# A change to a kernel

A Trainium2 kernel in Tile for eight cores. Each change is traced through the code before it is run; then its result is given, and at the end why.

## The inputs

From the reference program:

~~~python
kernel_name = 'mk_adj_resnorm_d4_adj_r2_ca4e2f'
~~~

The reference program's inputs, by name, type and shape, before any split over the cores:

~~~text
x: bfloat16 [1354, 256]
adj: bfloat16 [1354, 1354]
L0_gnn_weight: bfloat16 [256, 256]
L1_gnn_W_sa: bfloat16 [256, 256]
L1_gnn_a_sa: bfloat16 [1, 512]
L1_gnn_W_gcnb: bfloat16 [256, 256]
L1_gnn_b_gcnb: bfloat16 [256]
L1_gnn_Wa: bfloat16 [1, 512]
L1_gnn_ba: bfloat16 [1]
L1_gnn_Wb: bfloat16 [1, 512]
L1_gnn_bb: bfloat16 [1]
L2_gnn_W: bfloat16 [256, 256]
L2_gnn_b: bfloat16 [256]
L3_gnn_W_stack: bfloat16 [2, 256, 512]
~~~

## The kernel

This version passes the check below. Lines that stand in the diff are not repeated here, as marked.

~~~python
import numpy as np
import concourse.bass as bass
from concourse import mybir
from concourse.masks import make_identity
A = mybir.AluOpType
F = mybir.ActivationFunctionType
BF = mybir.dt.bfloat16
F32 = mybir.dt.float32
X = mybir.AxisListType.X
ET = mybir.EngineType
NK = 11
PB = 42
KB = 112
L = 128 + PB
TAIL = 1242
BIG = 1e30
EPS = 1e-5
COL = [128 * k for k in range(8)] + [1024, 1136, TAIL]
KP = [128] * 8 + [KB] * 3
TILES = ((0, 128), (1, PB))
BANKS = ((0, 3), (3, 6), (6, 8), (8, 11))
def input_shard_spec():
    return {}
def kernel(tc, ins, outs):
    nc = tc.nc
    V, S, G, PE, SP = nc.vector, nc.scalar, nc.gpsimd, nc.tensor, nc.sync
    x, adj, out = ins["x"], ins["adj"], outs[0]
    pid = SP.partition_id()
    vtab = np.ones((8, PB, 1), np.float32)
    for c in range(8):
        for r in range(14):
            if 14 * c + r < 6:
                vtab[c, 28 + r, 0] = 0.0
    vt_dram = nc.inline_tensor(vtab, name="own_valid")
    from contextlib import ExitStack
    with ExitStack() as es:
        cst = es.enter_context(tc.sbuf_pool(name="cst", bufs=1))
        wk = es.enter_context(tc.sbuf_pool(name="wk", bufs=2))
        psd = es.enter_context(tc.psum_pool(name="psd", bufs=1))
        pss = es.enter_context(tc.psum_pool(name="pss", bufs=7))
        def ct(shape, dt, name):
            return cst.tile(shape, dt, name=name)
        def ps(bf=False):
            if bf:
                return pss.tile([128, 1024], BF, name="ps")
            return pss.tile([128, 512], F32, name="ps")
        XA, XB, XTA, XTB = {}, {}, {}, {}
        for n in (1, 2):
            XA[n] = ct([128, 2, 8, 128], BF, f"xga{n}")
        for n in (3, 4, 5):
            XA[n] = ct([128, 8, 256], BF, f"xga{n}")
        for n in (1, 2, 3, 4, 5):
            XB[n] = ct([KB, 3, 256], BF, f"xgb{n}")
        for n in (3, 4):
            XTA[n] = ct([128, 2, 8, 128], BF, f"xtga{n}")
            XTB[n] = ct([128, 2, 3, KB], BF, f"xtgb{n}")
        srgA = ct([128, 8, 2], F32, "srgA")
        srgB = ct([KB, 3, 2], F32, "srgB")
        cdA = ct([128, 8], F32, "cdA")
        cdB = ct([PB, 8], F32, "cdB")
        shared = [t[:] for d in (XA, XB, XTA, XTB) for t in d.values()] + [srgA[:], srgB[:], cdA[:], cdB[:]]
        cc = es.enter_context(tc.collective(replica_groups=[list(range(8))], shared_outs=shared, sems=22))
        es.enter_context(tc.manual_schedule(engines={ET.PE, ET.Activation, ET.DVE, ET.Pool, ET.SP}))
        sems = iter(cc.sems)
        def bcast(dst, src, pat, rearrange=False):
            s = next(sems)
            kw = {"rearrange": pat} if rearrange else {"repeat": pat}
            inc = cc.remote_dma_broadcast_einops(dst, src, remote_sem=s, sizes={"r": 14} if "r)" in pat else None, **kw)
            cc.wait_inc(s, inc, acquire=[dst])
        w0 = ct([128, 2, 256], BF, "w0")
        xa = ct([128, NK, 256], BF, "xa")
        ar = ct([128, 1354], BF, "ar")
        br = ct([PB, 1354], BF, "br")
        x0 = ct([128, 2, 256], BF, "x0")
        adjv = adj[1024:1248, :].rearrange("(k c r) n -> c k r n", c=8, r=14)
        adjt = adj[TAIL:1354, :].rearrange("(c r) n -> c r n", r=14)
        xv = x[1024:1248, :].rearrange("(k c r) n -> c k r n", c=8, r=14)
        xt = x[TAIL:1354, :].rearrange("(c r) n -> c r n", r=14)
        S.preload_act_table_set("exp_and_others")
        S.dma_start(out=w0[:], in_=ins["L0_gnn_weight"].rearrange("(h p) f -> p h f", p=128))
        S.dma_start(out=xa[:, 0:4, :], in_=x[0:512, :].rearrange("(k p) f -> p k f", p=128))
        SP.dma_start(out=ar[:, 0:768], in_=adj[bass.ds(pid * 128, 128), 0:768])
# ... lines 83 to 91 stand in the diff
        ownv = ct([PB, 1], F32, "ownv")
        SP.dma_start(out=ownv[:], in_=vt_dram[bass.ds(pid, 1), :, :])
        zer = ct([128, 512], BF, "zer")
        V.memset(zer[:], 0.0)
        ident = ct([128, 128], BF, "ident")
        make_identity(nc, ident[:])
        adjT = ct([128, NK, L], BF, "adjT")
        V.memset(adjT[96:128, 8:11, :], 0.0)
        onesb = ct([128, 128], BF, "onesb")
        V.memset(onesb[:], 1.0)
        vones = ct([128, 2], BF, "vones")
        V.memset(vones[:], 1.0)
        V.memset(vones[0:6, 1:2], 0.0)
        epsc = ct([128, 1], F32, "epsc")
        V.memset(epsc[:], EPS)
        mhalf = ct([128, 1], F32, "mhalf")
        V.memset(mhalf[:], -0.5)
        srs = ct([128, 2], F32, "srs")
        V.memset(srs[:, 0:1], 1.0)
# ... lines 111 to 124 stand in the diff
        SP.dma_start(out=bias1[:, 257:258], in_=ins["L1_gnn_bb"][:].unsqueeze(0))
        w2 = ct([128, 2, 256], BF, "w2")
        SP.dma_start(out=w2[:], in_=ins["L2_gnn_W"].rearrange("(h p) f -> p h f", p=128))
        b2 = ct([128, 256], BF, "b2")
# ... lines 129 to 139 stand in the diff
        S.activation(sw[:], w0[:], F.Sign)
        for gi, (k0, k1) in enumerate(BANKS):
            pt = ps(True)
            Pk = KP[k0]
            for k in range(k0, k1):
                o = (k - k0) * L
                PE.transpose(pt[0:Pk, o:o + 128], ar[:, COL[k]:COL[k] + Pk], ident[:])
                PE.transpose(pt[0:Pk, o + 128:o + L], br[:, COL[k]:COL[k] + Pk], ident[0:PB, 0:PB])
            dst = adjT[0:Pk, k0:k1, :].rearrange("p k i -> p (k i)")
            n = (k1 - k0) * L
            if gi % 2 == 0:
# ... lines 151 to 156 stand in the diff
        bwT = ct([128, 2, 256], BF, "bwT")
        pt = ps(True)
        for h in range(2):
            for q in range(2):
                PE.transpose(pt[:, h * 256 + q * 128:h * 256 + q * 128 + 128], sw[:, q, h * 128:h * 128 + 128], ident[:])
        S.copy(bwT[:].rearrange("p h f -> p (h f)"), pt[:, 0:512])
        def aggmm(pt, h, k, lhs, mat):
            PE.matmul(pt[:, h * 256:h * 256 + L], lhsT=lhs, rhs=mat[0:KP[k], k, :],
                      start=(k == 0 and h == 0), stop=(k == NK - 1), skip_group_check=True)
        def evac2(pt, name):
            st = wk.tile([128, 2, L], BF, name=name)
            V.tensor_copy(st[:, 0, :], pt[:, 0:L])
            S.copy(st[:, 1, :], pt[:, 256:256 + L])
            return st
        def dense(st, t, w_of, n, extra=None):
            P = TILES[t][1]
            pt = ps()
            for h in range(2):
                PE.matmul(pt[0:P, 0:n], lhsT=st[:, h, 128 * t:128 * t + P], rhs=w_of(h),
                          start=(h == 0), stop=(h == 1 and extra is None), skip_group_check=True)
            if extra is not None:
                extra(pt, P, t)
            return pt
        def wt(shape, dt, name):
            return wk.tile(shape, dt, name=name)
        def ln_stats(y, t, P):
            st = wt([128, 6], F32, f"bst{t}")
            mv = wt([128, 2], F32, f"bmv{t}")
            V.bn_stats(st[0:P], y)
            return st, mv
        def ln_aggr(st, mv, t, P, pool):
            rs = wt([128, 1], F32, f"brs{t}")
            V.bn_aggr(mv[0:P], st[0:P])
            if pool:
                V.tensor_scalar(out=mv[0:P, 1:2], in0=mv[0:P, 1:2], scalar1=EPS, scalar2=None, op0=A.add)
                G.tensor_tensor(out=rs[0:P], in0=mv[0:P, 1:2], in1=mhalf[0:P], op=A.pow)
            else:
                S.activation(rs[0:P], mv[0:P, 1:2], F.Ln, bias=epsc[0:P])
                S.activation(rs[0:P], rs[0:P], F.Exp, scale=-0.5)
            return rs
        def ln_apply(y, mv, rs, P, dst):
            V.tensor_scalar(out=dst, in0=y, scalar1=mv[0:P, 0:1], scalar2=rs[0:P], op0=A.subtract, op1=A.mult)
        def tv(T, t, h):
            P = TILES[t][1]
            return T[:, 256 * t + h * P:256 * t + (h + 1) * P]
        def pe_T(xs, t):
            P = TILES[t][1]
            pt = ps(True)
            for h in range(2):
                PE.transpose(pt[:, h * P:h * P + P], xs[0:P, t, h * 128:h * 128 + 128], ident[0:P, 0:P])
            return pt
        wlr = ct([128, 2, 2], F32, "wlr")
        junk = ct([128, 256], F32, "junk")
        wlb = ct([128, 2, 128], BF, "wlb")
        wrb = ct([128, 2, 128], BF, "wrb")
        p0 = ps()
        for k in range(NK):
            for h in range(2):
                aggmm(p0, h, k, ba[0:KP[k], k, h * 128:h * 128 + 128], adjT)
        for s in (1, 0):
            for h in range(2):
                V.tensor_tensor_reduce(out=junk[:], in0=wsa[:, h, :], in1=abc[:, s * 256:s * 256 + 256],
# ... lines 219 to 224 stand in the diff
        wrr = ct([128, 256], F32, "wrr")
# ... lines 226 to 236 stand in the diff
        srr = ct([128, 2], F32, "srr")
        y = [wt([128, 256], F32, f"y{t}") for t in range(2)]
        def y_l0(t, P):
            V.scalar_tensor_tensor(out=y[t][0:P], in0=po[t][0:P, 0:256], scalar=0.0, in1=x0[0:P, t, :], op0=A.max, op1=A.add)
        def sr(t, P):
            V.tensor_tensor_reduce(out=junk[0:P], in0=x1[0:P, t, :], in1=wrr[0:P], op0=A.mult, op1=A.add,
                                   scale=1.0, scalar=0.0, accum_out=srr[0:P, t:t + 1])
            V.tensor_scalar(out=sro[0:P, t, :], in0=srs[0:P], scalar1=srr[0:P, t:t + 1], scalar2=None, op0=A.mult)
        y_l0(0, 128)
        stA, mvA = ln_stats(y[0][:], 0, 128)
# ... lines 247 to 288 stand in the diff
        for h in range(2):
            for k in range(8, NK):
                aggmm(pT, h, k, x1k(k, h), adjT)
        eT = ct([128, NK, L], BF, "eT")
        def extra1(pt, P, t):
            for h in range(2):
                PE.matmul(pt[0:P, 256:258], lhsT=tv(x1T, t, h), rhs=wab[:, 2 + h, :], start=False, stop=False, skip_group_check=True)
            PE.matmul(pt[0:P, 0:258], lhsT=onesb[0:1, 0:P], rhs=bias1[:], start=False, stop=True, skip_group_check=True)
        for k in range(NK):
            K = KP[k]
            u = wk.tile([128, L], F32, name="u", bufs=4)
            sg = srgA[:, k, :] if k < 8 else srgB[:, k - 8, :]
            V.scalar_tensor_tensor(out=u[0:K], in0=slb[0:K], scalar=sg[:, 0:1], in1=bigm[0:K, k, :], op0=A.add, op1=A.max)
            S.activation(eT[0:K, k, :], u[0:K], F.Exp, bias=sg[:, 1:2], scale=-0.99)
            if k == 7:
                Ts = wk.tile([128, 2, L], BF, name="aggs")
# ... lines 305 to 313 stand in the diff
        for t, P in TILES:
            th[t] = wt([128, 2], F32, f"th{t}")
            cab[t] = wt([128, 2], F32, f"cab{t}")
            zb[t] = wt([128, 256], F32, f"zb{t}")
            rr[t] = wt([128, 1], F32, f"rr{t}")
# ... lines 319 to 371 stand in the diff
            for g in range(2):
                pt = ps(True)
                for q in range(2):
                    for h in range(2):
# ... lines 376 to 385 stand in the diff
            for h in range(2):
                for q in range(2):
# ... lines 388 to 405 stand in the diff
        V.reciprocal(rcd[0:PB, 1:2], rcd[0:PB, 1:2])
        base = ct([128, 2, 256], F32, "base")
        for t, P in TILES:
# ... lines 409 to 415 stand in the diff
        def y_l2(t, P):
            V.scalar_tensor_tensor(out=y[t][0:P], in0=po[t][0:P, 0:256], scalar=rcd[0:P, t:t + 1], in1=base[0:P, t, :], op0=A.mult, op1=A.add)
        def emit_T(n, xs, xT, t):
            pt = pe_T(xs, t)
# ... lines 420 to 426 stand in the diff
                bcast(XTB[n][:], xT[:, 256:340].rearrange("p (h i) -> p h i", h=2), "R p h (k r) -> S p h k (R r)")
        def emit_N(n, xs):
            bcast(XA[n][:], xs[:, 0, :], "R p f -> S p R f")
            bcast(XB[n][:], xs[0:PB, 1, :], "R (k r) f -> S (R r) k f")
        y_l2(0, 128)
# ... lines 432 to 442 stand in the diff
        def gat(l, n, xs, xsT, between, emit):
            pq = ps()
            for g in range(2):
                for h in range(2):
                    for t, P in TILES:
                        PE.matmul(pq[:, g * 256 + 128 * t:g * 256 + 128 * t + P], lhsT=M[:, l, h, g * 128:g * 128 + 128], rhs=tv(xsT, t, h),
                                  start=(g == 0 and h == 0 and t == 0), stop=(h == 1), skip_group_check=True)
            qT = evac2(pq, "qT")
            between()
            sc = [ps() for _ in range(4)]
            def score(k, h):
                b = next(i for i, (k0, k1) in enumerate(BANKS) if k0 <= k < k1)
                o = (k - BANKS[b][0]) * L
                lhs = XTA[n][:, h, k, :] if k < 8 else XTB[n][:, h, k - 8, :]
                PE.matmul(sc[b][0:KP[k], o:o + L], lhsT=lhs, rhs=qT[:, h, :],
                          start=(h == 0 and k == BANKS[b][0]), stop=False, skip_group_check=True)
            for h in range(2):
                for k in range(8):
                    score(k, h)
            for h in range(2):
# ... lines 463 to 518 stand in the diff
                V.scalar_tensor_tensor(out=z[t][0:P], in0=po[t][0:P, 0:256], scalar=rS[0:P, t:t + 1], in1=xs[0:P, t, :], op0=A.mult, op1=A.add)
            emit(mkz, z)
        x4 = ct([128, 2, 256], BF, "x4")
        x4T = ct([128, 340], BF, "x4T")
# ... lines 523 to 529 stand in the diff
            mkz(1, PB)
            leaky(x4[0:PB, 1, :], z[1][0:PB])
            fill(2)
# ... lines 533 to 540 stand in the diff
            y = [wt([128, 256], F32, f"y{t}") for t in range(2)]
            def fin(t, P):
                mkz(t, P)
                leaky(y[t][0:P], z[t][0:P])
                V.tensor_tensor(out=y[t][0:P], in0=y[t][0:P], in1=x3[0:P, t, :], op=A.add)
                st, mv = ln_stats(y[t][0:P], t, P)
                return mv, ln_aggr(st, mv, t, P, False)
            mvA, rsA = fin(0, 128)
            mkz(1, PB)
            ln_apply(y[0][:], mvA, rsA, 128, x6[:, 0, :])
            bcast(XA[5][:], x6[:, 0, :], "R p f -> S p R f")
            leaky(y[1][0:PB], z[1][0:PB])
            V.tensor_tensor(out=y[1][0:PB], in0=y[1][0:PB], in1=x3[0:PB, 1, :], op=A.add)
            st, mvB = ln_stats(y[1][0:PB], 1, PB)
# ... lines 555 to 561 stand in the diff
~~~

## The check

Each version is built for the chip and then run in the instruction-level simulator with its race detector on. The run must end, and the outputs must be finite and agree with the reference within bounds. A version can fail by a data race, a semaphore race, a deadlock, NaN or inf, wrong values, a read of memory that it has not written, or a refusal by the build. The simulator fills memory that was never written with NaN and refuses most reads of bytes that still belong to an earlier tile. Tile gives a tile its slot at its first write; tiles of one tag take their slots in the order in which the code first writes them, while other ready work may be reordered; a deadlock over slots is found when the kernel is built. The race detector takes semaphore waits and drains, with what follows from them, as order. Queue order serves between TensorE's matmuls and transposes, except in the row-tile case below; on another engine it does not order a compute instruction's write after an earlier compute instruction's read, whatever the distance. It also counts as data races, when nothing orders them, two engines on one PSUM bank and 32-partition quadrant, reads included; two matmuls from different row tiles of one tiling mode into one bank and quadrant; and two Pool instructions in which different Q7 cores both read or both write the same 16 partitions, the cores being counted from each operand's start partition. A wait on an engine's compute instruction covers its earlier compute instructions. Most reads of SBUF or PSUM bytes last written under another tensor's name are refused, padding included.

## Change 1, to the kernel above

~~~diff
--- before.py
+++ after.py
@@ -83,9 +83,9 @@
         SP.dma_start(out=br[0:28, :], in_=adjv[bass.ds(pid, 1), :, :, :])
         SP.dma_start(out=br[28:42, :], in_=adjt[bass.ds(pid, 1), :, :])
         SP.dma_start(out=ar[:, 768:1354], in_=adj[bass.ds(pid * 128, 128), 768:1354])
-        S.dma_start(out=xa[:, 4:8, :], in_=x[512:1024, :].rearrange("(k p) f -> p k f", p=128))
-        S.dma_start(out=xa[0:KB, 8:10, :], in_=x[1024:1248, :].rearrange("(k p) f -> p k f", p=KB))
-        S.dma_start(out=xa[0:KB, 10, :], in_=x[TAIL:1354, :])
+        SP.dma_start(out=xa[:, 4:8, :], in_=x[512:1024, :].rearrange("(k p) f -> p k f", p=128))
+        SP.dma_start(out=xa[0:KB, 8:10, :], in_=x[1024:1248, :].rearrange("(k p) f -> p k f", p=KB))
+        SP.dma_start(out=xa[0:KB, 10, :], in_=x[TAIL:1354, :])
         SP.dma_start(out=x0[:, 0, :], in_=x[bass.ds(pid * 128, 128), :])
         SP.dma_start(out=x0[0:28, 1, :], in_=xv[bass.ds(pid, 1), :, :, :])
         SP.dma_start(out=x0[28:42, 1, :], in_=xt[bass.ds(pid, 1), :, :])
@@ -111,14 +111,9 @@
         V.memset(srs[:, 1:2], -0.01)
         rcd = ct([128, 2], F32, "rcd")
         wsa = ct([128, 2, 256], BF, "wsa")
-        G.dma_start(out=wsa[:], in_=ins["L1_gnn_W_sa"].rearrange("(h p) f -> p h f", p=128))
         abc = ct([128, 512], BF, "abc")
-        G.dma_start(out=abc[:], in_=ins["L1_gnn_a_sa"][:, :].broadcast_to([128, 512]))
         wb = ct([128, 2, 258], BF, "wb")
-        G.dma_start(out=wb[:, :, 0:256], in_=ins["L1_gnn_W_gcnb"].rearrange("(h p) f -> p h f", p=128))
         wab = ct([128, 4, 2], BF, "wab")
-        G.dma_start(out=wab[:, :, 0:1], in_=ins["L1_gnn_Wa"].rearrange("o (q p) -> p q o", p=128))
-        G.dma_start(out=wab[:, :, 1:2], in_=ins["L1_gnn_Wb"].rearrange("o (q p) -> p q o", p=128))
         bias1 = ct([1, 258], BF, "bias1")
         SP.dma_start(out=bias1[:, 0:256], in_=ins["L1_gnn_b_gcnb"][:].unsqueeze(0))
         SP.dma_start(out=bias1[:, 256:257], in_=ins["L1_gnn_ba"][:].unsqueeze(0))
@@ -129,11 +124,19 @@
         SP.dma_start(out=b2[:], in_=ins["L2_gnn_b"][:].unsqueeze(0).broadcast_to([128, 256]))
         w3 = ct([128, 2, 2, 512], BF, "w3")
         SP.dma_start(out=w3[:], in_=ins["L3_gnn_W_stack"].rearrange("l (h p) f -> p l h f", p=128))
+        onef = ct([1, 1], F32, "onef")
+        V.memset(onef[:], 1.0)
+        arm = ct([128, 1354], BF, "arm")
+        brm = ct([PB, 1354], BF, "brm")
+        bigm = ct([128, NK, L], BF, "bigm")
+        maskT = ct([128, NK, L], BF, "maskT")
+        G.tensor_scalar(out=arm[:], in0=ar[:], scalar1=0.0, scalar2=None, op0=A.not_equal)
+        G.tensor_scalar(out=brm[:], in0=br[:], scalar1=0.0, scalar2=ownv[:], op0=A.not_equal, op1=A.mult)
         dummy = psd.tile([128, 512], F32, name="dummy")
         def fill(n, N=512):
             for _ in range(n):
                 PE.matmul(dummy[:, 0:N], lhsT=zer[:, 0:128], rhs=zer[:, 0:N], start=True, stop=True, skip_group_check=True)
-        fill(8)
+        fill(10)
         ba = ct([128, NK, 256], BF, "ba")
         V.tensor_scalar(out=ba[:, 0:4, :], in0=xa[:, 0:4, :], scalar1=0.0, scalar2=None, op0=A.is_gt)
         sw = ct([128, 2, 256], BF, "sw")
@@ -151,6 +154,12 @@
                 V.tensor_copy(dst, pt[0:Pk, 0:n])
             else:
                 S.copy(dst, pt[0:Pk, 0:n])
+            if gi == 1:
+                S.dma_start(out=wsa[:], in_=ins["L1_gnn_W_sa"].rearrange("(h p) f -> p h f", p=128))
+                S.dma_start(out=abc[:], in_=ins["L1_gnn_a_sa"][:, :].broadcast_to([128, 512]))
+                S.dma_start(out=wb[:, :, 0:256], in_=ins["L1_gnn_W_gcnb"].rearrange("(h p) f -> p h f", p=128))
+                S.dma_start(out=wab[:, :, 0:1], in_=ins["L1_gnn_Wa"].rearrange("o (q p) -> p q o", p=128))
+                S.dma_start(out=wab[:, :, 1:2], in_=ins["L1_gnn_Wb"].rearrange("o (q p) -> p q o", p=128))
         V.memset(adjT[0:6, 10, :], 0.0)
         V.tensor_scalar(out=ba[:, 4:8, :], in0=xa[:, 4:8, :], scalar1=0.0, scalar2=None, op0=A.is_gt)
         V.tensor_scalar(out=ba[0:KB, 8:11, :], in0=xa[0:KB, 8:11, :], scalar1=0.0, scalar2=None, op0=A.is_gt)
@@ -219,6 +228,7 @@
                                        op0=A.mult, op1=A.add, scale=1.0, scalar=0.0, accum_out=wlr[:, h, s:s + 1])
         for h in range(2):
             V.tensor_scalar(out=wrb[:, h, :], in0=ident[:], scalar1=wlr[:, h, 1:2], scalar2=None, op0=A.mult)
+        V.tensor_scalar(out=bigm[:], in0=adjT[:], scalar1=0.0, scalar2=BIG, op0=A.is_equal, op1=A.mult)
         pwr = ps()
         for h in range(2):
             PE.matmul(pwr[:, h * 128:h * 128 + 128], lhsT=onesb[:], rhs=wrb[:, h, :], start=(h == 0), stop=True, skip_group_check=True)
@@ -226,11 +236,12 @@
         t0 = evac2(p0, "aggs")
         po = [dense(t0, t, lambda h: bwT[:, h, :], 256) for t in range(2)]
         S.copy(wrr[:], pwr[:, 0:256])
-        fill(7)
-        arm = ct([128, 1354], BF, "arm")
-        brm = ct([PB, 1354], BF, "brm")
-        bigm = ct([128, NK, L], BF, "bigm")
-        maskT = ct([128, NK, L], BF, "maskT")
+        pC = ps()
+        for k in range(NK):
+            PE.matmul(pC[0:KP[k], k:k + 1], lhsT=arm[:, COL[k]:COL[k] + KP[k]], rhs=onesb[:, 0:1], start=(k == 0), stop=False, skip_group_check=True)
+        for k in range(NK):
+            PE.matmul(pC[0:KP[k], k:k + 1], lhsT=brm[:, COL[k]:COL[k] + KP[k]], rhs=onesb[0:PB, 0:1], start=False, stop=True, skip_group_check=True)
+        cds = ct([128, NK], F32, "cds")
         x1 = ct([128, 2, 256], BF, "x1")
         x1T = ct([128, 340], BF, "x1T")
         sro = ct([128, 2, 2], F32, "sro")
@@ -247,42 +258,42 @@
         rsA = ln_aggr(stA, mvA, 0, 128, True)
         y_l0(1, PB)
         stB, mvB = ln_stats(y[1][0:PB], 1, PB)
+        rsB = ln_aggr(stB, mvB, 1, PB, True)
         ln_apply(y[0][:], mvA, rsA, 128, x1[:, 0, :])
-        rsB = ln_aggr(stB, mvB, 1, PB, True)
-        for h in range(2):
-            bcast(XA[1][:, h], x1[:, 0, h * 128:h * 128 + 128], "R p f -> S p R f")
-            if h == 0:
-                sr(0, 128)
-                bcast(srgA[:], sro[:, 0, :], "R p f -> S p R f")
+        bcast(XA[1][:, 0], x1[:, 0, 0:128], "R p f -> S p R f")
+        bcast(XA[1][:, 1], x1[:, 0, 128:256], "R p f -> S p R f")
         pt = pe_T(x1, 0)
         S.copy(x1T[:, 0:256], pt[:, 0:256])
+        for h in range(2):
+            V.tensor_scalar(out=wlb[:, h, :], in0=onesb[:], scalar1=wlr[:, h, 0:1], scalar2=None, op0=A.mult)
         ln_apply(y[1][0:PB], mvB, rsB, PB, x1[0:PB, 1, :])
-        bcast(XB[1][:], x1[0:PB, 1, :], "R (k r) f -> S (R r) k f")
-        for h in range(2):
-            V.tensor_scalar(out=wlb[:, h, :], in0=onesb[:], scalar1=wlr[:, h, 0:1], scalar2=None, op0=A.mult)
-        sr(1, PB)
-        bcast(srgB[:], sro[0:PB, 1, :], "R (k r) f -> S (R r) k f")
         fill(2)
         pt = pe_T(x1, 1)
         S.copy(x1T[:, 256:340], pt[:, 0:84])
-        V.tensor_scalar(out=bigm[:], in0=adjT[:], scalar1=0.0, scalar2=BIG, op0=A.is_equal, op1=A.mult)
+        sr(0, 128)
+        bcast(srgA[:], sro[:, 0, :], "R p f -> S p R f")
+        bcast(XB[1][:], x1[0:PB, 1, :], "R (k r) f -> S (R r) k f")
+        sr(1, PB)
+        bcast(srgB[:], sro[0:PB, 1, :], "R (k r) f -> S (R r) k f")
         slb = ct([128, L], F32, "slb")
         psl = ps()
         for h in range(2):
             for t, P in TILES:
                 PE.matmul(psl[:, 128 * t:128 * t + P], lhsT=wlb[:, h, :], rhs=tv(x1T, t, h), start=(h == 0 and t == 0), stop=(h == 1), skip_group_check=True)
-        for h in range(2):
-            for t, P in TILES:
-                PE.matmul(psl[0:P, 256 + t:257 + t], lhsT=tv(x1T, t, h), rhs=wlb[:, h, 0:1], start=False, stop=(h == 1), skip_group_check=True)
         S.copy(slb[:], psl[:, 0:L])
-        eg = ct([128, 2], F32, "eg")
-        for t, P in TILES:
-            S.activation(eg[0:P, t:t + 1], psl[0:P, 256 + t:257 + t], F.Exp, scale=0.01)
+        eg = ct([1, L], F32, "eg")
+        S.activation(eg[:], slb[0:1, :], F.Exp, scale=0.01)
+        S.copy(cds[:, 0:8], pC[:, 0:8])
+        S.copy(cds[0:KB, 8:11], pC[0:KB, 8:11])
+        bcast(cdA[:], cds[:, 0:8], "R p S -> S p R", rearrange=True)
+        bcast(cdB[:], cds[0:KB, 8:11], "R (S r) k -> S (k r) R", rearrange=True)
         V.tensor_copy(wb[:, :, 256:258], wab[:, 0:2, :])
+        fill(1)
         def x1k(k, h):
             return XA[1][:, h, k, :] if k < 8 else XB[1][:, k - 8, h * 128:h * 128 + 128]
         pT = ps()
         pU = ps()
+        pR = ps()
         for h in range(2):
             for k in range(8):
                 aggmm(pT, h, k, x1k(k, h), adjT)
@@ -305,9 +316,7 @@
                 V.tensor_copy(Ts[:], pT[:, :].rearrange("p (h f) -> p h f", h=2)[:, :, 0:L])
             for h in range(2):
                 aggmm(pU, h, k, x1k(k, h), eT)
-            for t, P in TILES:
-                PE.matmul(pU[0:P, 440 + t:441 + t], lhsT=eT[0:K, k, 128 * t:128 * t + P], rhs=onesb[0:K, 0:1],
-                          start=False, stop=(k == NK - 1), skip_group_check=True)
+            PE.matmul(pR[0:1, 0:L], lhsT=onesb[0:K, 0:1], rhs=eT[0:K, k, :], start=(k == 0), stop=(k == NK - 1), skip_group_check=True)
             if k == 8:
                 pBt = [dense(Ts, t, lambda h: wb[:, h, :], 258, extra1) for t in range(2)]
         th, cab, zb, rr = {}, {}, {}, {}
@@ -319,53 +328,20 @@
             S.activation(th[t][0:P], pBt[t][0:P, 256:258], F.Tanh, scale=0.5)
             V.tensor_scalar(out=cab[t][0:P, 1:2], in0=th[t][0:P, 1:2], scalar1=1.0, scalar2=None, op0=A.add)
         V.tensor_scalar(out=maskT[:], in0=adjT[:], scalar1=0.0, scalar2=None, op0=A.not_equal)
+        Rrow = ct([1, L], F32, "Rrow")
+        V.scalar_tensor_tensor(out=Rrow[:], in0=eg[:], scalar=EPS, in1=pR[0:1, 0:L], op0=A.mult, op1=A.add)
         Us = evac2(pU, "aggs2")
+        def row_to_cols(pt, row, c0):
+            for t, P in TILES:
+                PE.matmul(pt[0:P, c0 + t:c0 + t + 1], lhsT=row[0:1, 128 * t:128 * t + P], rhs=onef[:], start=(c0 == 0 and t == 0), stop=True, skip_group_check=True)
+        pRc = ps()
+        row_to_cols(pRc, Rrow, 0)
         x2 = ct([128, 2, 256], BF, "x2")
         pAt = [dense(Us, t, lambda h: wsa[:, h, :], 256) for t in range(2)]
         for t, P in TILES:
-            V.scalar_tensor_tensor(out=rr[t][0:P], in0=eg[0:P, t:t + 1], scalar=EPS, in1=pU[0:P, 440 + t:441 + t], op0=A.mult, op1=A.add)
-            V.reciprocal(rr[t][0:P], rr[t][0:P])
+            V.reciprocal(rr[t][0:P], pRc[0:P, t:t + 1])
             V.scalar_tensor_tensor(out=cab[t][0:P, 0:1], in0=th[t][0:P, 0:1], scalar=1.0, in1=rr[t][0:P], op0=A.add, op1=A.mult)
             S.activation(zb[t][0:P], pBt[t][0:P, 0:256], F.Copy, scale=cab[t][0:P, 1:2])
-        pD = ps()
-        for k in range(NK):
-            for t, P in TILES:
-                PE.matmul(pD[0:P, t:t + 1], lhsT=maskT[0:KP[k], k, 128 * t:128 * t + P], rhs=onesb[0:KP[k], 0:1],
-                          start=(k == 0 and t == 0), stop=(k == NK - 1), skip_group_check=True)
-        fill(6)
-        y = [wt([128, 256], F32, f"y{t}") for t in range(2)]
-        tz = [wt([128, 256], F32, f"tz{t}") for t in range(2)]
-        def z_l1(t, P):
-            V.scalar_tensor_tensor(out=zb[t][0:P], in0=pAt[t][0:P, 0:256], scalar=cab[t][0:P, 0:1], in1=zb[t][0:P], op0=A.mult, op1=A.add)
-            S.activation(tz[t][0:P], zb[t][0:P], F.Tanh, scale=0.25)
-        def y_l1(t, P):
-            V.scalar_tensor_tensor(out=y[t][0:P], in0=tz[t][0:P], scalar=0.5, in1=x1[0:P, t, :], op0=A.mult, op1=A.add)
-        z_l1(0, 128)
-        z_l1(1, PB)
-        y_l1(0, 128)
-        stA, mvA = ln_stats(y[0][:], 0, 128)
-        rsA = ln_aggr(stA, mvA, 0, 128, True)
-        y_l1(1, PB)
-        stB, mvB = ln_stats(y[1][0:PB], 1, PB)
-        ln_apply(y[0][:], mvA, rsA, 128, x2[:, 0, :])
-        rsB = ln_aggr(stB, mvB, 1, PB, True)
-        for h in range(2):
-            bcast(XA[2][:, h], x2[:, 0, h * 128:h * 128 + 128], "R p f -> S p R f")
-        S.preload_act_table_set("natural_log_exp_and_others")
-        V.tensor_scalar(out=arm[:], in0=ar[:], scalar1=0.0, scalar2=None, op0=A.not_equal)
-        ln_apply(y[1][0:PB], mvB, rsB, PB, x2[0:PB, 1, :])
-        bcast(XB[2][:], x2[0:PB, 1, :], "R (k r) f -> S (R r) k f")
-        V.tensor_scalar(out=brm[:], in0=br[:], scalar1=0.0, scalar2=ownv[:], op0=A.not_equal, op1=A.mult)
-        pC = ps()
-        for k in range(NK):
-            PE.matmul(pC[0:KP[k], k:k + 1], lhsT=arm[:, COL[k]:COL[k] + KP[k]], rhs=onesb[:, 0:1], start=(k == 0), stop=False, skip_group_check=True)
-        for k in range(NK):
-            PE.matmul(pC[0:KP[k], k:k + 1], lhsT=brm[:, COL[k]:COL[k] + KP[k]], rhs=onesb[0:PB, 0:1], start=False, stop=True, skip_group_check=True)
-        cds = ct([128, NK], F32, "cds")
-        V.tensor_copy(cds[:, 0:8], pC[:, 0:8])
-        V.tensor_copy(cds[0:KB, 8:11], pC[0:KB, 8:11])
-        bcast(cdA[:], cds[:, 0:8], "R p S -> S p R", rearrange=True)
-        bcast(cdB[:], cds[0:KB, 8:11], "R (S r) k -> S (k r) R", rearrange=True)
         M = ct([128, 2, 2, 256], BF, "M")
         def m_T(l):
             wT = wt([128, 4, 256], BF, "wT")
@@ -376,10 +352,7 @@
                         PE.transpose(pt[:, q * 256 + h * 128:q * 256 + h * 128 + 128],
                                      w3[:, l, h, (2 * g + q) * 128:(2 * g + q) * 128 + 128], ident[:])
                 dst = wT[:, 2 * g:2 * g + 2, :].rearrange("p a b -> p (a b)")
-                if g == 0:
-                    S.copy(dst, pt[:, 0:512])
-                else:
-                    V.tensor_copy(dst, pt[:, 0:512])
+                S.copy(dst, pt[:, 0:512])
             return wT
         def m_mm(l, wT):
             pt = ps()
@@ -388,18 +361,40 @@
                     PE.matmul(pt[:, h * 256:h * 256 + 256], lhsT=wT[:, q, h * 128:h * 128 + 128], rhs=wT[:, 2 + q, :],
                               start=(h == 0 and q == 0), stop=(q == 1), skip_group_check=True)
             S.copy(M[:, l].rearrange("p a b -> p (a b)"), pt[:])
-        m_mm(0, m_T(0))
+        pDr = ps()
+        for k in range(NK):
+            PE.matmul(pDr[0:1, 0:L], lhsT=onesb[0:KP[k], 0:1], rhs=maskT[0:KP[k], k, :], start=(k == 0), stop=(k == NK - 1), skip_group_check=True)
+        Drow = ct([1, L], F32, "Drow")
+        pD = ps()
+        y = [wt([128, 256], F32, f"y{t}") for t in range(2)]
+        tz = [wt([128, 256], F32, f"tz{t}") for t in range(2)]
+        def z_l1(t, P):
+            V.scalar_tensor_tensor(out=zb[t][0:P], in0=pAt[t][0:P, 0:256], scalar=cab[t][0:P, 0:1], in1=zb[t][0:P], op0=A.mult, op1=A.add)
+            S.activation(tz[t][0:P], zb[t][0:P], F.Tanh, scale=0.25)
+        def y_l1(t, P):
+            V.scalar_tensor_tensor(out=y[t][0:P], in0=tz[t][0:P], scalar=0.5, in1=x1[0:P, t, :], op0=A.mult, op1=A.add)
+        z_l1(0, 128)
+        z_l1(1, PB)
+        S.copy(Drow[:], pDr[0:1, 0:L])
+        row_to_cols(pD, Drow, 0)
+        wT0 = m_T(0)
+        fill(4)
+        y_l1(0, 128)
+        stA, mvA = ln_stats(y[0][:], 0, 128)
+        rsA = ln_aggr(stA, mvA, 0, 128, True)
+        y_l1(1, PB)
+        stB, mvB = ln_stats(y[1][0:PB], 1, PB)
+        ln_apply(y[0][:], mvA, rsA, 128, x2[:, 0, :])
+        rsB = ln_aggr(stB, mvB, 1, PB, True)
+        for h in range(2):
+            bcast(XA[2][:, h], x2[:, 0, h * 128:h * 128 + 128], "R p f -> S p R f")
+        S.preload_act_table_set("natural_log_exp_and_others")
+        ln_apply(y[1][0:PB], mvB, rsB, PB, x2[0:PB, 1, :])
+        bcast(XB[2][:], x2[0:PB, 1, :], "R (k r) f -> S (R r) k f")
+        m_mm(0, wT0)
+        m_mm(1, m_T(1))
         def x2k(k, h):
             return XA[2][:, h, k, :] if k < 8 else XB[2][:, k - 8, h * 128:h * 128 + 128]
-        pY = ps()
-        for h in range(2):
-            for k in range(8):
-                aggmm(pY, h, k, x2k(k, h), maskT)
-        for h in range(2):
-            for k in range(8, NK):
-                aggmm(pY, h, k, x2k(k, h), maskT)
-        Ys = evac2(pY, "aggs")
-        po = [dense(Ys, t, lambda h: w2[:, h, :], 256) for t in range(2)]
         V.tensor_reduce(out=rcd[:, 0:1], in_=cdA[:], axis=X, op=A.add)
         V.tensor_reduce(out=rcd[0:PB, 1:2], in_=cdB[:], axis=X, op=A.add)
         V.reciprocal(rcd[:, 0:1], rcd[:, 0:1])
@@ -409,7 +404,16 @@
             dd = wt([128, 1], F32, f"dd{t}")
             V.tensor_tensor(out=dd[0:P], in0=rcd[0:P, t:t + 1], in1=pD[0:P, t:t + 1], op=A.mult)
             V.scalar_tensor_tensor(out=base[0:P, t, :], in0=b2[0:P], scalar=dd[0:P], in1=x2[0:P, t, :], op0=A.mult, op1=A.add)
-        fill(8)
+        pY = ps()
+        for h in range(2):
+            for k in range(8):
+                aggmm(pY, h, k, x2k(k, h), maskT)
+        for h in range(2):
+            for k in range(8, NK):
+                aggmm(pY, h, k, x2k(k, h), maskT)
+        Ys = evac2(pY, "aggs")
+        po = [dense(Ys, t, lambda h: w2[:, h, :], 256) for t in range(2)]
+        fill(7)
         x3 = ct([128, 2, 256], BF, "x3")
         x3T = ct([128, 340], BF, "x3T")
         y = [wt([128, 256], F32, f"y{t}") for t in range(2)]
@@ -420,7 +424,7 @@
             if t == 0:
                 S.copy(xT[:, 0:128], pt[:, 0:128])
                 bcast(XTA[n][:, 0], xT[:, 0:128], "R p i -> S p R i")
-                V.tensor_copy(xT[:, 128:256], pt[:, 128:256])
+                S.copy(xT[:, 128:256], pt[:, 128:256])
                 bcast(XTA[n][:, 1], xT[:, 128:256], "R p i -> S p R i")
             else:
                 S.copy(xT[:, 256:340], pt[:, 0:84])
@@ -432,11 +436,11 @@
         stA, mvA = ln_stats(y[0][:], 0, 128)
         rsA = ln_aggr(stA, mvA, 0, 128, False)
         y_l2(1, PB)
-        ln_apply(y[0][:], mvA, rsA, 128, x3[:, 0, :])
-        emit_T(3, x3, x3T, 0)
         stB, mvB = ln_stats(y[1][0:PB], 1, PB)
         rsB = ln_aggr(stB, mvB, 1, PB, False)
+        ln_apply(y[0][:], mvA, rsA, 128, x3[:, 0, :])
         ln_apply(y[1][0:PB], mvB, rsB, PB, x3[0:PB, 1, :])
+        emit_T(3, x3, x3T, 0)
         fill(2)
         emit_T(3, x3, x3T, 1)
         emit_N(3, x3)
@@ -463,56 +467,71 @@
                 for k in range(8, NK):
                     score(k, h)
             c1 = wt([128, 3 * L], BF, "c1")
-            c2 = wt([128, 2 * L], BF, "c2")
             mp = wt([128, L], BF, "mp")
+            m2 = wt([128, L], BF, "m2")
             m3 = wt([128, L], BF, "m3")
-            V.tensor_reduce(out=mp[:], in_=sc[0][:, 0:3 * L].rearrange("p (k i) -> p i k", i=L), axis=X, op=A.max)
+            def rmax(dst, b, K):
+                w = (BANKS[b][1] - BANKS[b][0]) * L
+                V.tensor_reduce(out=dst[0:K], in_=sc[b][0:K, 0:w].rearrange("p (k i) -> p i k", i=L), axis=X, op=A.max)
+            def tmax(o, a, b):
+                V.tensor_tensor(out=o, in0=a, in1=b, op=A.max)
+            rmax(mp, 0, 128)
             S.copy(c1[:], sc[1][:, 0:3 * L])
-            S.copy(c2[:], sc[2][:, 0:2 * L])
-            V.tensor_tensor(out=c1[:, 0:2 * L], in0=c1[:, 0:2 * L], in1=c2[:], op=A.max)
-            V.tensor_reduce(out=m3[0:KB], in_=sc[3][0:KB, 0:3 * L].rearrange("p (k i) -> p i k", i=L), axis=X, op=A.max)
-            V.tensor_tensor(out=c1[:, 0:L], in0=c1[:, 0:L], in1=c1[:, L:2 * L], op=A.max)
-            V.tensor_tensor(out=mp[:], in0=mp[:], in1=c1[:, 2 * L:3 * L], op=A.max)
-            V.tensor_tensor(out=mp[:], in0=mp[:], in1=c1[:, 0:L], op=A.max)
-            V.tensor_tensor(out=mp[0:KB], in0=mp[0:KB], in1=m3[0:KB], op=A.max)
-            fill(6)
+            rmax(m2, 2, 128)
+            tmax(c1[:, 0:L], c1[:, 0:L], c1[:, L:2 * L])
+            tmax(mp[:], mp[:], m2[:])
+            tmax(c1[:, 0:L], c1[:, 0:L], c1[:, 2 * L:3 * L])
+            rmax(m3, 3, KB)
+            tmax(mp[:], mp[:], c1[:, 0:L])
+            tmax(mp[0:KB], mp[0:KB], m3[0:KB])
+            fill(4)
             mrow = wt([128, 2], F32, "mrow")
             dg = wt([128, 2, 128], BF, "dg")
             pm = ps(True)
             for t, P in TILES:
                 PE.transpose(pm[0:P, 128 * t:128 * t + 128], mp[:, 128 * t:128 * t + P], ident[:])
-            fill(1)
+            fill(2)
             for t, P in TILES:
                 V.tensor_reduce(out=mrow[0:P, t:t + 1], in_=pm[0:P, 128 * t:128 * t + 128], axis=X, op=A.max)
+            for t, P in TILES:
                 V.tensor_scalar(out=dg[0:P, t, 0:P], in0=ident[0:P, 0:P], scalar1=mrow[0:P, t:t + 1], scalar2=-1.0, op0=A.mult, op1=A.mult)
-            for b, (k0, k1) in enumerate(BANKS):
-                nk = k1 - k0
-                K = KP[k0]
+            def madd(b):
+                nk = BANKS[b][1] - BANKS[b][0]
+                K = KP[BANKS[b][0]]
                 for t, P in TILES:
                     PE.matmul(sc[b][0:K, 0:nk * L].rearrange("p (k i) -> p k i", i=L)[:, :, 128 * t:128 * t + P],
                               lhsT=onesb[0:P, 0:K], rhs=dg[0:P, t, 0:P].unsqueeze(1).broadcast_to([P, nk, P]),
                               start=False, stop=True, skip_group_check=True)
+            for b in range(3):
+                madd(b)
             ex = wt([128, NK, L], BF, "ex")
             am = wt([128, NK, L], BF, "am")
             pX = ps()
+            pS = ps()
+            Srow = wt([1, L], F32, "Srow")
             for b, (k0, k1) in enumerate(BANKS):
                 K = KP[k0]
                 S.activation(ex[0:K, k0:k1, :].rearrange("p k i -> p (k i)"), sc[b][0:K, 0:(k1 - k0) * L], F.Exp)
                 V.tensor_tensor(out=am[0:K, k0:k1, :], in0=ex[0:K, k0:k1, :], in1=adjT[0:K, k0:k1, :], op=A.mult)
                 for k in range(k0, k1):
                     vc = vones[0:K, 1:2] if k == 10 else vones[0:K, 0:1]
-                    for t, P in TILES:
-                        PE.matmul(pX[0:P, 440 + t:441 + t], lhsT=ex[0:K, k, 128 * t:128 * t + P], rhs=vc,
-                                  start=(k == 0 and t == 0), stop=(k == NK - 1), skip_group_check=True)
+                    PE.matmul(pS[0:1, 0:L], lhsT=vc, rhs=ex[0:K, k, :], start=(k == 0), stop=(k == NK - 1), skip_group_check=True)
+                if b == 0:
+                    madd(3)
+                if b == 3:
+                    V.tensor_copy(Srow[:], pS[0:1, 0:L])
                 for k in range(k0, k1):
                     for h in range(2):
                         lhs = XA[n][:, k, h * 128:h * 128 + 128] if k < 8 else XB[n][:, k - 8, h * 128:h * 128 + 128]
                         PE.matmul(pX[:, h * 256:h * 256 + L], lhsT=lhs, rhs=am[0:K, k, :],
-                                  start=False, stop=(k == NK - 1), skip_group_check=True)
+                                  start=(k == 0 and h == 0), stop=(k == NK - 1), skip_group_check=True)
+            pSc = ps()
+            row_to_cols(pSc, Srow, 0)
+            fill(1)
             aX = evac2(pX, "aggs")
             rS = wt([128, 2], F32, "rS")
             for t, P in TILES:
-                V.reciprocal(rS[0:P, t:t + 1], pX[0:P, 440 + t:441 + t])
+                V.reciprocal(rS[0:P, t:t + 1], pSc[0:P, t:t + 1])
             po = [dense(aX, t, lambda h: w3[:, l, h, 0:256], 256) for t in range(2)]
             z = [wt([128, 256], F32, f"z{t}") for t in range(2)]
             def mkz(t, P):
@@ -523,7 +542,7 @@
         def leaky(dst, zz):
             V.scalar_tensor_tensor(out=dst, in0=zz, scalar=0.01, in1=zz, op0=A.mult, op1=A.max)
         def emit4(mkz, z):
-            fill(4)
+            fill(2)
             mkz(0, 128)
             leaky(x4[:, 0, :], z[0][:])
             emit_T(4, x4, x4T, 0)
@@ -533,8 +552,7 @@
             emit_T(4, x4, x4T, 1)
             emit_N(4, x4)
         def between3():
-            m_mm(1, m_T(1))
-            fill(1)
+            fill(3)
         gat(0, 3, x3, x3T, between3, emit4)
         x6 = ct([128, 2, 256], BF, "x6")
         def emit5(mkz, z):
@@ -555,7 +573,7 @@
             rsB = ln_aggr(st, mvB, 1, PB, False)
             ln_apply(y[1][0:PB], mvB, rsB, PB, x6[0:PB, 1, :])
             bcast(XB[5][:], x6[0:PB, 1, :], "R (k r) f -> S (R r) k f")
-        gat(1, 4, x4, x4T, lambda: fill(6), emit5)
+        gat(1, 4, x4, x4T, lambda: fill(3), emit5)
         SP.dma_start(out=out[0:1024, :].rearrange("(k p) f -> p k f", p=128), in_=XA[5][:])
         S.dma_start(out=out[1024:1248, :].rearrange("(k p) f -> p k f", p=KB), in_=XB[5][:, 0:2, :])
         SP.dma_start(out=out[1248:1354, :], in_=XB[5][6:KB, 2, :])
~~~

### Trace

1. Hunks in order.
 - Three `xa` loads move from the ACT queue to SP.
 - Five Pool loads (`wsa, abc, wb, wab` twice) leave. `onef` is new; `arm, brm, bigm, maskT` are declared early; Pool writes `arm, brm`; fill is 10.
 - The five loads return on the ACT queue after bank group `gi == 1`.
 - `bigm` is computed before `pwr`.
 - `pC` is built after `po`; `cds` is declared there.
 - Layer 0 order: `rsB` earlier, `sr`/`srg` broadcasts later, `wlb` earlier; `eg` becomes `[1, L]`; `cds` is copied by ACT; `cdA, cdB` are broadcast earlier; `pR` is new.
 - Row sums go into `pR` partition 0 instead of `pU` columns 440, 441.
 - `Rrow`, `row_to_cols`, `pRc`; then `pDr`, `Drow`, `pD`; m_T/m_mm for both layers move; `base` goes before `pY`.
 - Layer 2: `emit_T` order, one copy V to S.
 - `gat`: `c2` dropped, `m2` added, `madd`, `pS`, `Srow`, `pSc`; fills change.

2. Loads. The moved ACT loads write BF tiles; does a hardware-generated DMA here need a cast, which the Trainium skill allows only from GpSimd? In the kernel `w0`, `b2`, `bias1` and `w3` are BF tiles loaded from `ins` through S and SP, so the float inputs reach the kernel as bf16 at least there; sibling weights of the same program give no sign of another dtype. `wab` moves 2-byte runs: 128 partitions times 4 is 512 runs, 32 per engine over 16, far below 65,535. First readers of `wsa, abc` are the `tensor_tensor_reduce` lines after the bank loop, so every tile has a writer earlier in the code.

3. Pool compares. `arm` reads `ar` (three loads cover 128 rows, 0:768 and 768:1354). `brm` reads `br` (28 + 14 = 42 rows) and `ownv [PB,1]`, loaded by SP earlier. All are SBUF. Do Q7 cores clash? Every operand starts at partition 0, so core k keeps partitions 16k to 16k+15 in both instructions. No clash follows.

4. `bigm` reads all of `adjT`. Are rows 112 to 127 of k = 8..10 written? `V.memset(adjT[96:128, 8:11, :], 0.0)` precedes, and the bank copy for k 8..10 writes 0:112. The memset of `adjT[0:6, 10, :]` also precedes. All 11 × 170 columns are written before the new position.

5. `pC`. First matmul k=0 has start, clearing the bank over four quadrants. k=1..10 have start False onto clear bits and overwrite; the `brm` pass adds, on columns with bits set. The last trip, k=10, writes 112 partitions; ACT reads `pC[0:KB, 8:11]`, exactly those. `cds[:, 0:8]` and `cds[0:KB, 8:11]` are what the broadcasts send.

6. `eg`. `slb` is `psl` with `wlb` as lhsT, ones scaled per input row by `wlr`, so every partition holds the same row vector. Hence `slb[0:1, :]` equals the old column values transposed. `Rrow = eg*EPS + pR`, all on partition 0, one PSUM input.

7. `pR`. k=0 starts, k=1..9 add, k=10 stops; K is 128 or 112, M is 1. Does it break `pU`, whose column-440 matmuls vanished? `aggmm` starts at k=0, h=0; h=1 finds clear bits and overwrites. Nothing in `pU` relied on the removed columns.

8. `row_to_cols`. t=0: lhsT `row[0:1, 0:128]`, rhs `onef[:]`, both fp32, start True, output partitions 0:128 column 0. t=1: `row[0:1, 128:170]`, partitions 0:42, column 1, bit clear, overwrite. Both lhsT start at partition 0, so one row tile. `onef` is memset on V. Fp32 operands are matched, and fp32 is a form matmul loads itself.

9. `pDr`, `pD`. `maskT` is written by V before; `pDr` contracts it by ones, giving the same degree as the deleted double loop. `dd` reads `pD[0:P, t:t+1]`, the two written columns.

10. PSUM slots, seven. Layer 1 by first write: pC, two transposes, psl, pT, pU, pR, pBt0, pBt1, pRc, pAt0, pAt1. At pBt1, live are pU, pR, pBt0, pBt1 (pC went with `cds`, psl with `slb`, pT with `Ts`). At pAt1, even counting pU and pR: pU, pR, pBt0, pBt1, pRc, pAt0, pAt1 = 7. Their readers stand earlier on V and ACT. `pDr` can wait for `Rrow`, `Us`, or `zb`, all emitted before it. Then pD lives across m_T(0), m_mm(0), m_T(1), m_mm(1), each evacuated by ACT before pY. No cycle.

11. `gat` slots: pq, sc0..3, pm, pS, pX is eight, but pq is released by `evac2` before. pSc can take pm's slot after `mrow`, or sc0's after its exp. The two `po` follow with sc1, sc2 or more free. Can PE wait on something behind it? `madd(3)` touches sc3, already owned. Exp of bank b needs only `madd(b)`, and `madd(3)` is issued in trip b=0. Closed.

12. Max chain. `mp` is bank 0, `m2` bank 2 (2L = 340 columns), `c1` bank 1 folded from three parts, `m3` rows 0:112 of bank 3. 3+2+3+3 = 11 keys, all folded into `mp`. In-place forms keep identical addresses for out and in0.

13. `pS` and `pX`. Trip b=0: pS k=0 starts; pX starts at k=0, h=0, h=1 overwrites clear bits. k=10 uses `vones[:, 1:2]`, zero on rows 0:6. `Srow` is copied in trip b=3 after the k=10 sum with stop. `pSc` then gives `rS`, as the old columns did.

14. Semaphores: layer 0: 2+1+1+1 = 5; cd 2; layer 1: 3; emit n=3 and 4: 5 each; final 2. Total 22, equal to `sems=22`. Each is used once, and destinations `cdA, cdB` are written once, so earlier sending overwrites no reader. How `wait_inc` is placed on engines is not printed; every core runs the same order and every send's source precedes it.

15. `wT0` and its successor are two tiles of tag `wT` with bufs 2. `z_l1` and `y_l1` are called after the rebinding of `y`. ACT table use: Tanh precedes the preload of the natural-log set, Ln and Exp follow. New space is some rows of 680 bytes while `c2` leaves; small.

16. Weighing. No fault was reached. The riskiest new access is the fp32 `row_to_cols` into a shared bank with a single start; it closes with `start=(c0 == 0 and t == 0)` on disjoint columns. Residual doubt lies in build rules for the moved HWDGE loads and the Pool compare. The forecast is a pass.

Verdict before the run: it passes the check (chance of passing: 82 in 100).

### Result

The version was refused by the build.

~~~text
AssertionError: tensor_scalar on nc.gpsimd: op0=not_equal and op1=bypass must each be one of bypass, add, subtract, mult, max, min, is_equal, is_gt, is_ge, is_le, is_lt, the Pool engine's TENSOR_SCALAR op set (neuron-cc: NCC_IXCG966 "Instruction engine check failed (Pool)"; a bit-vector op pair is a Vector-engine-only form there, NCC_IBIR766). not_equal and the bit-vector ops run on nc.vector.tensor_scalar; divide, pow, mod and abs_max on neither engine's tensor_scalar
~~~

## Trying a fix

The message refuses a `tensor_scalar` on the Pool engine whose op0 is `not_equal` and whose op1 is `bypass`. Those are the operators of the new line `G.tensor_scalar(out=arm[:], in0=ar[:], ...)`, which has no second operator. Pool's printed set holds `is_equal` and the order compares, but not `not_equal`. The build stops there, so the next line, `brm`, with `not_equal` and `mult`, would be refused in the same way. Before the change both compares stood on `V`, late in layer 1. The change moved them early and changed their engine; the engine is the fault. Trace step 3 looked only at operands and core ranges. A repair can supply `not_equal` on an engine that has it. `V` is named by the message, and already runs this pair of operators; the early place stays. No other printed `G.tensor_scalar` remains.

~~~diff
--- before.py
+++ after.py
@@ -131,6 +131,6 @@
         bigm = ct([128, NK, L], BF, "bigm")
         maskT = ct([128, NK, L], BF, "maskT")
-        G.tensor_scalar(out=arm[:], in0=ar[:], scalar1=0.0, scalar2=None, op0=A.not_equal)
-        G.tensor_scalar(out=brm[:], in0=br[:], scalar1=0.0, scalar2=ownv[:], op0=A.not_equal, op1=A.mult)
+        V.tensor_scalar(out=arm[:], in0=ar[:], scalar1=0.0, scalar2=None, op0=A.not_equal)
+        V.tensor_scalar(out=brm[:], in0=br[:], scalar1=0.0, scalar2=ownv[:], op0=A.not_equal, op1=A.mult)
         dummy = psd.tile([128, 512], F32, name="dummy")
         def fill(n, N=512):
~~~

Both lines take the form that built before the change, on the same operands. In its queue `V` now waits for the loads of `ar`, `br` and `ownv`; those have no printed input from `V`, so no cycle arises. No tile, slot or semaphore is added. The refusal came before any run, so a later fault may be hidden: a cast in the five moved loads, SBUF space, or the fp32 `row_to_cols`. These keep the forecast below certainty. Chance of passing: 80 in 100.

The patched version passed the check.

The pass confirms that both compares are legal on `V` and that the early place builds and runs; the patched version was not run on a chip. It cures the fault for the check. It gives up Pool's share: the masks now stand in `V`'s queue before the `ba` compares. Another place to mend is the operators on Pool: `is_equal` twice for `arm`, `is_equal` then `is_lt` against `ownv` for `brm`; this was not run.

## Why change 1 failed

The deciding rule comes from the build's message: an instruction's operators are judged against the set of the engine that issues it, and Pool's `tensor_scalar` set is narrower than VectorE's. Before the change `V.tensor_scalar` made both masks, and that protected these lines.

On a chip. The build refuses this version, so no program exists and nothing reaches a chip.

The trace in hindsight. Step 3 went wrong. It visited the two Pool lines and checked loads, row counts, memory and the Q7 core map, but never the operator: "No clash follows" closed it with `op0=A.not_equal` unexamined. It took for granted that a `tensor_scalar` legal on VectorE is legal on Pool. The diff showed the deleted `V.tensor_scalar` forms and the new `G.tensor_scalar` ones, so an engine change under one operator was plain. The kernel's existing Pool arithmetic, `G.tensor_tensor(... op=A.pow)`, is another instruction and vouches for nothing here. Step 16 named "the Pool compare" as doubt but followed it nowhere.

Step 3 also counts three loads of `ar`, where the code has two, columns 0:768 and 768:1354. Step 2's count holds per load: `wab` takes two loads of 512 two-byte runs each, 32 per engine per load. Step 11's slot argument holds: eight tiles are first written after `pq` (`sc` four, `pm`, `pS`, `pX`, `pSc`), so `pSc` needs one of the earlier ones released, as the step says. The patched version passed with the rest of the change in place, so the moved loads, the fp32 `row_to_cols`, the slots and the 22 semaphores raised no second fault in the check.

To carry over. When a `tensor_scalar` moves from VectorE to Pool, check each of its operators against the Pool set for that very instruction; `not_equal` is outside it, so the compare stays on VectorE or is rebuilt from listed operators.
